# A change to a kernel

A Trainium2 kernel in raw Bass. Each change is traced through the code before it is run; then its result is given, and at the end why.

## The inputs

From the reference program:

~~~python
kernel_name = 'mk_gnn_preln_d2_gnn_r8_896af3'
_drawn_inputs = setup_inputs
def setup_inputs(seed: int=0):
    np.random.seed(seed)
    _w = jnp.asarray
    def _rec_inputs():
        import jax
        import jax.numpy as jnp
        _gk = jax.random.key(seed)
        x = -8.776e-05 + 1 * jax.random.normal(jax.random.fold_in(_gk, 1), (1250, 512), jnp.float32)
        _s = jax.random.randint(jax.random.fold_in(_gk, 2), (20000,), 0, 1250, jnp.int32)
        _d = jax.random.randint(jax.random.fold_in(_gk, 3), (20000,), 0, 1250, jnp.int32)
        _loop = jnp.arange(1250, dtype=jnp.int32)
        src = jnp.concatenate([_s, _d, _loop])
        dst = jnp.concatenate([_d, _s, _loop])
        _o = jnp.argsort(dst, stable=True)
        src = src[_o]
        dst = dst[_o]
        edge_weight = jax.random.uniform(jax.random.fold_in(_gk, 13), (41250,), jnp.float32, 0.0, 0.999998)
        return (x, src, dst, edge_weight)
    x, src, dst, edge_weight = _rec_inputs()
    def _L0_gnn_setup():
        import jax, jax.numpy as jnp
        import numpy as np
        N_NODES = 1250
        N_EDGES = 20000
        D_FEAT = 512
        OUT_CH = 512
        key = jax.random.key(seed)
        k1, k2, k3, k4 = jax.random.split(key, 4)
        x = jax.random.normal(k1, (N_NODES, D_FEAT), dtype=jnp.float32)
        edge_index = jax.random.randint(k2, (N_EDGES, 2), 0, N_NODES, dtype=jnp.int64)
        W = jax.random.normal(k3, (OUT_CH, 2 * D_FEAT), dtype=jnp.float32) / np.sqrt(2 * D_FEAT)
        b = jax.random.normal(k4, (OUT_CH,), dtype=jnp.float32) * 0.01
        return {'x': x, 'edge_index': edge_index, 'num_local_nodes': N_NODES, 'W': W, 'b': b}
    _L0_gnn_all = _L0_gnn_setup()
    _L0_gnn_in = {k: v for k, v in _L0_gnn_all.items() if k in ('W', 'b')}
    del _L0_gnn_all
    def _L1_gnn_setup():
        import jax, jax.numpy as jnp
        import numpy as np
        N_NODES = 12500
        N_EDGES = 50000
        IN_FT = 512
        OUT_FT = 512
        key = jax.random.key(seed)
        k_feat, k_ei, k_ew, k_w, k_a = jax.random.split(key, 5)
        feat = jax.random.normal(k_feat, (N_NODES, IN_FT), dtype=jnp.float32)
        edge_index = jax.random.randint(k_ei, (2, N_EDGES), 0, N_NODES, dtype=jnp.int64)
        edge_weight = jax.random.uniform(k_ew, (N_EDGES,), dtype=jnp.float32)
        bound = float(np.sqrt(6.0 / (IN_FT + OUT_FT)))
        W = jax.random.uniform(k_w, (OUT_FT, IN_FT), dtype=jnp.float32, minval=-bound, maxval=bound)
        alpha = jnp.array(0.25, dtype=jnp.float32)
        return {'feat': feat, 'edge_index': edge_index, 'edge_weight': edge_weight, 'num_nodes': N_NODES, 'W': W, 'alpha': alpha}
    _L1_gnn_all = _L1_gnn_setup()
    _L1_gnn_in = {k: v for k, v in _L1_gnn_all.items() if k in ('W', 'alpha')}
    del _L1_gnn_all
    return {'x': x, 'src': src, 'dst': dst, 'edge_weight': edge_weight, 'L0_gnn_W': _L0_gnn_in['W'], 'L0_gnn_b': _L0_gnn_in['b'], 'L1_gnn_W': _L1_gnn_in['W'], 'L1_gnn_alpha': _L1_gnn_in['alpha']}
def setup_inputs(seed=0):
    import zlib
    import numpy as np
    out = dict(_drawn_inputs(seed))
    spreads = {}
    factors = {'L0_gnn_b': 3.811}
    for name, (base, spread) in spreads.items():
        noise = np.random.default_rng([zlib.crc32(name.encode()), seed]).standard_normal(out[name].shape)
        drawn = base * np.exp(spread * noise) if base else spread * noise
        out[name] = jnp.asarray(drawn.astype(out[name].dtype))
    for name, factor in factors.items():
        out[name] = (out[name] * factor).astype(out[name].dtype)
    return out
~~~

## The kernel

This version passes the check below. Parts that the changes do not touch are left out, as marked.

~~~python
from contextlib import ExitStack
import concourse.bass as bass
from concourse import mybir
ALU = mybir.AluOpType
ACT = mybir.ActivationFunctionType
AX = mybir.AxisListType
F32 = mybir.dt.float32
F32R = mybir.dt.float32r
BF16 = mybir.dt.bfloat16
F16 = mybir.dt.float16
I32 = mybir.dt.int32
U16 = mybir.dt.uint16
# ... lines 13 to 17 left out
NBLK = N // BN
NBKT = NBLK * NBLK
EROWS = 125
ECOLS = E // EROWS
# ... lines 22 to 24 left out
PAIR = 2
# ... lines 26 to 31 left out
NT = MIXC + PURE
AGRP = MGRP + NGRP
# ... lines 34 to 41 left out
RING = 6
CHUNK = 66
NCHUNK = ECOLS // CHUNK
# ... lines 45 to 50 stand in the diff
FIRST = [sum(at < k for at, _ in PE_COLS) for k in range(NCHUNK + 1)]
ACT_BEFORE = [sum(KINDS[k][c] == "A" for k, c in PE_COLS[:q]) for q in range(len(PE_COLS))]
DVE_BEFORE = [sum(KINDS[k][c] == "V" for k, c in PE_COLS[:q]) for q in range(len(PE_COLS))]
# ... lines 54 to 56 left out
SPLIT = (slice(0, 112), slice(112, BN))
X_PARTS = (slice(0, 2), slice(2, NBLK))
BASES_AT, PREFIX_AT, PICK_AT, SLOTS_AT = 4, 9, 14, 30
COUNT_BACK, COPY_BACK = 7, 1
# ... lines 61 to 66 left out
KC = D // P
# ... lines 68 to 74 left out
def build(nc, x, src, dst, edge_weight, w0, b0, w1, alpha, out):
    rows_dram = nc.dram_tensor("edge_rows", [2, AGRP, GRP * P], BF16).ap()
    table_dram = nc.dram_tensor("edge_table", [1 + P * NT, TABLE_FIELDS], F32).ap()
    with ExitStack() as top:
        def sb(name, shape, dt, scope=top, side="left"):
            return scope.enter_context(nc.sbuf_tensor(name, shape, dt, side=side))
        def sem(name):
            return top.enter_context(nc.semaphore(name))
        S = sb("S", [P, NBLK, D], F32)
        ident = sb("ident", [P, P], F32)
# ... lines 85 to 95 left out
        with ExitStack() as digits:
            dig_s = sb("dig_s", [EROWS, NBLK, ECOLS], BF16, digits)
            dig_d = sb("dig_d", [EROWS, NBLK, ECOLS], BF16, digits)
# ... lines 99 to 105 left out
        with ExitStack() as early:
            w_in = sb("w_in", [P, KC, 2 * D], F32, early, "right")
            zeros = sb("zeros", [P, NT, TABLE_FIELDS], F32, early, "right")
            def early_sb(name, shape, dt):
                return sb(name, shape, dt, early, "right")
            ones = early_sb("ones", [P, P], F32)
            before = early_sb("before", [P, P], F32)
# ... lines 113 to 116 left out
            spread_sum = early_sb("spread_sum", [HCOLS * NBLK, NBLK, NBLK], F32)
            zt = early_sb("zt", [EROWS, NBKT], F32)
            tiles_of = early_sb("tiles_of", [EROWS, NBKT], F32)
            tiles_to = early_sb("tiles_to", [EROWS, NBKT], F32)
            tile_base = early_sb("tile_base", [EROWS, NBKT], F32)
            slot_base = early_sb("slot_base", [EROWS, NBKT], F32)
            both = early_sb("both", [EROWS, NMIX], F32)
# ... lines 124 to 132 stand in the diff
        scope_ab = ExitStack()
        a_hi = sb("a_hi", [BN, NBLK * D], F32R, scope_ab, "right")
        a_lo = sb("a_lo", [BN, NBLK * D], F32R, scope_ab, "right")
        b_hi = sb("b_hi", [BN, NBLK * D], F32R, scope_ab, "right")
        b_lo = sb("b_lo", [BN, NBLK * D], F32R, scope_ab, "right")
        with ExitStack() as scope:
            def sb1(name, shape, dt, where=scope):
                return sb(name, shape, dt, where)
# ... lines 141 to 153 left out
            with ExitStack() as ranks:
                hot = sb1("hot", [EROWS + 3, NBKT, CHUNK], BF16, ranks)
# ... lines 156 to 162 left out
            hot_room = sb1("hot_room", [P, NBKT * CHUNK], BF16)
            weight_all = raw[:, :, W_AT]
            iota = sb1("iota", [P, NT + 1], F32)
# ... lines 166 to 175 stand in the diff
            lane = sb1("lane", [EROWS, 2, CHUNK], F32)
            row_no = sb1("row_no", [EROWS, ECOLS], I32)
            mix_no = sb1("mix_no", [EROWS, ECOLS], F32)
            in_mix = sb1("in_mix", [EROWS, CHUNK], BF16)
            bkt_small = sb1("bkt_small", [NBKT, 8], F32)
            w0T = [sb1(f"w0T_{part}", [P, 2 * KC, D], F32R) for part in ("hi", "lo")]
# ... lines 182 to 184 left out
            h1T = [sb1(f"h1T_{part}", [P, KC, BN + 1], F32R) for part in ("hi", "lo")]
            sums = sb1("sums", [BN, 3, NBLK], F32)
            psum = scope.enter_context(nc.psum_tensor("psum1", [P, 8, 512], F32))
            code_ps = psum[:, 0, 0:NT]
            weight_ps = psum[:, 1, 0:NT]
# ... lines 190 to 198 stand in the diff
            dst_in = sem("dst_in")
            weight_in = sem("weight_in")
            x_in = [sem(f"x_in{part}") for part in range(2)]
            w_loaded = sem("w_loaded")
            small_in = sem("small_in")
            consts = sem("consts")
# ... lines 205 to 223 left out
            counted = sem("counted")
            count_out = sem("count_out")
# ... lines 226 to 230 left out
            upper_in = sem("upper_in")
            slot_bases = sem("slot_bases")
# ... lines 233 to 239 stand in the diff
            act_pieces = sem("act_pieces")
            dve_pieces = sem("dve_pieces")
# ... lines 242 to 263 left out
            with nc.Block() as block:
                @block.sync
                def _(sp):
                    for rows in SPLIT:
                        sp.dma_start(src_i[rows], src.rearrange("(p c) -> p c", p=EROWS)[rows]).then_inc(src_in, 16)
                    for part, blocks in enumerate(X_PARTS):
                        for rows in SPLIT:
                            sp.dma_start(S[rows, blocks], x.rearrange("(b p) d -> p b d", p=BN)[rows, blocks]).then_inc(x_in[part], 16)
                        if part == 0:
                            sp.dma_start(w_in[:], w0.rearrange("(o p) i -> p o i", p=P)).then_inc(w_loaded, 16)
                    sp.dma_start(bias_row[:], b0.rearrange("(a d) -> a d", a=1)).then_inc(small_in, 16)
                    sp.dma_start(alpha_t[:], alpha.rearrange("(a d) -> a d", a=1).to_broadcast([P, 1])).then_inc(small_in, 16)
                    sp.wait_ge(cleared, 1)
                    sp.dma_start(table_dram[1:1 + P * NT].rearrange("(p t) f -> p (t f)", p=P),
                                 zeros.rearrange("p t f -> p (t f)")).then_inc(cleared_dram, 16)
# ... lines 279 to 286 stand in the diff
                                         base_up.rearrange("s d c -> s (d c)")).then_inc(upper_in, 16)
                    for k in range(2):
                        sp.wait_ge(scattered[k], 16 * SENT[k])
                    sp.wait_ge(slots_ready, NCHUNK)
                    sp.dma_start(raw.rearrange("p t f -> p (t f)"),
                                 table_dram[1:1 + P * NT].rearrange("(p t) f -> p (t f)", p=P)).then_inc(table_in, 16)
                    sp.wait_ge(table_in, 16)
                    sp.wait_ge(small_in, 32)
                @block.gpsimd
                def _(pool):
                    steps = [0]
                    def own(ins):
                        steps[0] += 1
                        ins.then_inc(pool_own, 1)
                        pool.wait_ge(pool_own, steps[0])
                    pool.iota(iota[:], [[1, NT + 1]], base=0, channel_multiplier=0,
                              allow_small_or_imprecise_dtypes=True).then_inc(consts, 1)
                    own(pool.memset(ones[:], 1.0))
                    pool.affine_select(out=ident[:], in_=ones[:], compare_op=ALU.is_equal, fill=0.0, base=0,
                                       pattern=[[-1, P]], channel_multiplier=1).then_inc(consts, 1)
                    own(pool.affine_select(out=before[:], in_=ones[:], compare_op=ALU.is_gt, fill=0.0, base=0,
                                           pattern=[[1, P]], channel_multiplier=-1))
# ... lines 309 to 314 stand in the diff
                                  allow_small_or_imprecise_dtypes=True))
                    pool.iota(minus_no[:], [[0, 1]], base=-1, channel_multiplier=-1,
                              allow_small_or_imprecise_dtypes=True).then_inc(consts, 1)
                    pool.tensor_copy(ones_r[:], ones[0:2, :]).then_inc(ones_row_r, 1)
                    own(pool.memset(all_one, 1.0))
                    own(pool.tensor_scalar(t1, n_bkt, -(NBLK - 1) / 2, 1.0 / NBLK, ALU.add, ALU.mult))
# ... lines 321 to 325 left out
                    pool.tensor_scalar(dst_coef, src_start, -float(NBLK), 1.0, ALU.mult, ALU.add).then_inc(table_coef, 1)
# ... lines 327 to 353 left out
                def _(dve):
                    steps = [0]
                    def own(ins):
                        steps[0] += 1
                        ins.then_inc(vstep, 1)
                        dve.wait_ge(vstep, steps[0])
                    def hot_of_block(k, s):
                        cols = slice(k * CHUNK, (k + 1) * CHUNK)
                        dve.tensor_tensor(hot[0:EROWS, s * NBLK:(s + 1) * NBLK, :], dig_d[:, :, cols],
                                          dig_s[:, s, cols].unsqueeze(1).to_broadcast([EROWS, NBLK, CHUNK]),
                                          ALU.mult).then_inc(hot_made, 1)
                    def bases(k):
                        dve.wait_ge(count_out, k + 1)
                        if k > 0:
                            dve.wait_ge(carried, k)
                        dve.tensor_tensor_scan(counts.rearrange("s d c -> s (d c)"), keep.rearrange("s d c -> s (d c)"),
# ... lines 370 to 376 stand in the diff
                        dve.tensor_tensor(base_lo[:], counts[:, :, 0:CHUNK], base_hi[:], ALU.subtract).then_inc(base_rows, 1)
                        dve.wait_ge(base_rows, 2 * k + 2)
                        dve.tensor_copy(counts[:, :, 0], counts[:, :, CHUNK]).then_inc(carried, 1)
                    def pick(k, g):
# ... lines 381 to 390 stand in the diff
                    def slots(k):
                        cols = slice(k * CHUNK, (k + 1) * CHUNK)
                        quotient, upper, whole, after = (planes[:, i, :] for i in range(4))
                        tile, at = tile_no[:, k % 2, :], lane[:, k % 2, :]
                        dve.wait_ge(picked, (k + 1) * NPICK)
                        own(dve.tensor_reduce(slot[:], planes.rearrange("p b c -> p c b"), AX.X, ALU.add))
# ... lines 397 to 408 left out
                    def column(q):
# ... lines 410 to 418 left out
                        else:
                            shape = [EROWS, PIECES, TILE]
                            dve.scalar_tensor_tensor(out=lane_piece[r][:], in0=iota[0:EROWS, 0:TILE].unsqueeze(1).to_broadcast(shape),
                                                     scalar=lane[:, k % 2, at:at + 1],
                                                     in1=fields[:, c, PIECE_AT:PIECE_AT + PIECES].unsqueeze(2).to_broadcast(shape),
                                                     op0=ALU.is_equal, op1=ALU.mult).then_inc(dve_pieces, 1)
# ... lines 425 to 437 left out
                    for f, digit in enumerate((dig_s, dig_d)):
                        for v in range(NBLK):
                            dve.tensor_scalar(digit[:, v, :], blk[:, f, :], float(v), None, ALU.is_equal).then_inc(digits_ready, 1)
                    dve.wait_ge(consts, 2)
# ... lines 442 to 447 stand in the diff
                    pair_of = blk_a[:, 1, :]
                    own(dve.tensor_scalar(pair_of, blk[:, 1, :], -0.5, 0.5, ALU.add, ALU.mult))
                    own(dve.tensor_scalar(pair_of, pair_of, MAGIC, 1.0 - MAGIC, ALU.add, ALU.add))
                    dve.scalar_tensor_tensor(out=mix_no[:], in0=blk[:, 0, :], scalar=float(NBP), in1=pair_of, op0=ALU.mult, op1=ALU.add)
# ... lines 452 to 454 left out
                    own(dve.tensor_tensor(masked[:], hist_ps.rearrange("p (d c) -> p d c", d=NBLK),
                                          same_col[:].unsqueeze(1).to_broadcast(shape), ALU.mult))
                    own(dve.tensor_reduce(by_col[:], masked[:], AX.X, ALU.add))
                    shape = [HCOLS * NBLK, NBLK, NBLK]
                    dve.tensor_tensor(spread_sum[:], same_blk[:].unsqueeze(2).to_broadcast(shape),
# ... lines 460 to 466 stand in the diff
                    dve.tensor_scalar(zt_p[:, :, 0], total_p[:, :, 0], -(TILE - 1) / 2, 1.0 / TILE, ALU.add, ALU.mult)
                    own(dve.tensor_reduce(both[:], total_p, AX.X, ALU.add))
                    own(dve.tensor_scalar(zt_p[:, :, 1], both[:], (TILE - 1) / 2 - TILE, 1.0 / TILE, ALU.add, ALU.mult))
# ... lines 470 to 481 left out
                    own(dve.scalar_tensor_tensor(out=start, in0=pair_b, scalar=float(PAIR), in1=first_of_blk,
                                                 op0=ALU.mult, op1=ALU.subtract))
                    by_blk = tile_base.rearrange("p (s d) -> p s d", s=NBLK)
                    dve.tensor_tensor(by_blk, zt.rearrange("p (s d) -> p s d", s=NBLK),
                                      start.unsqueeze(2).to_broadcast([EROWS, NBLK, NBLK]), ALU.add).then_inc(base_ready, 1)
                    dve.wait_ge(base_ready, 1)
                    dve.tensor_scalar(slot_p[:, :, 0], base_p[:, :, 0], float(TILE), None, ALU.mult)
# ... lines 489 to 501 stand in the diff
                    upper_bits = local[:, 0, :]
                    own(dve.scalar_tensor_tensor(out=upper_bits, in0=node_f[:, 0, :], scalar=float(TILE), in1=node_f[:, 1, :],
                                                 op0=ALU.mult, op1=ALU.add))
                    own(dve.scalar_tensor_tensor(out=upper_bits, in0=blk[:, 0, :], scalar=-float(BN * TILE), in1=upper_bits,
                                                 op0=ALU.mult, op1=ALU.add))
# ... lines 507 to 510 left out
                    dve.tensor_scalar(fields[:].bitcast(I32)[:, :, CODE_AT], upper_bits, float(SHIFT_S * TILE + 1) - UPPER,
                                      65536.0, ALU.add, ALU.mult).then_inc(code_ready, 1)
# ... lines 513 to 520 left out
                    for k in range(NCHUNK):
                        for i in range(FIRST[k + 1] - FIRST[k]):
                            q = FIRST[k] + i
                            column(q)
                            if k == 0 and i == 1:
# ... lines 526 to 528 left out
                                dve.tensor_tensor(shift[0:BN, :], neg_mean[0:BN, :], rstd[0:BN, :], ALU.mult).then_inc(rstd_ready, 1)
                            b, stage = divmod(q - REST_AT, STEP)
                            if stage == 0 and 0 <= b < NBLK:
                                low_of_h(b)
# ... lines 533 to 540 stand in the diff
                                    if i == PICK_AT + g // 2 * 2:
                                        pick(k + 1, g)
                                if i == SLOTS_AT:
# ... lines 544 to 559 left out
                    own(dve.scalar_tensor_tensor(out=local_d[:, 0:MIXC], in0=odd[:], scalar=1.0, in1=local_d[:, 0:MIXC],
                                                 op0=ALU.add, op1=ALU.mult))
                    dve.tensor_scalar(local_o[:], local_d[:, 0:MIXC], -1.0, None, ALU.mult)
                @block.tensor
                def _(pe):
                    def count(k, cols):
                        for c in cols:
# ... lines 567 to 574 stand in the diff
                        n = k * NPICK + g
# ... lines 576 to 582 stand in the diff
                        pe.matmul(psum[0:EROWS, 3 + n % 3, 0:nb * CHUNK], before_b[0:EROWS + 3, 0:EROWS],
                                  hot[:, g * PICK:g * PICK + nb, :].rearrange("p b c -> p (b c)"),
                                  start=True, stop=True).then_inc(prefixed, 1)
                    def place(q):
# ... lines 587 to 592 left out
                        for f in range(PIECES):
                            mm = pe.matmul(code_ps if f == 0 else weight_ps, lane_piece[r][:, f, :], hot_tile[r][:],
                                           start=(q == 0 and f < 2), stop=True, skip_group_check=True)
                        mm.then_inc(placed, 1)
                    def turn_w(i):
                        if i >= 2:
                            pe.wait_ge(w_lo, i - 1)
                        for o in range(KC):
                            mm = pe.matmul(psum[:, 6 + i % 2, o * P:(o + 1) * P], w_in[:, o, i * P:(i + 1) * P], ident[:],
                                           start=(o == 0), stop=(o == KC - 1), skip_group_check=True)
                        mm.then_inc(w_ps, 1)
# ... lines 604 to 612 left out
                    def turn_h(b):
# ... lines 614 to 616 left out
                        for c in range(KC):
                            mm = pe.transpose(turn_ps[:, c, :], h1[:, c * P:(c + 1) * P], ident[0:BN, 0:BN])
                        mm.then_inc(h_ps, 1)
                    def product(b, m, c):
# ... lines 621 to 633 left out
                        mm = pe.matmul(ps, h1T[1][:, c, 0:BN], w0T[0][:, m * KC + c, :], start=False, stop=(c == KC - 1))
                        if c == KC - 1:
                            mm.then_inc(ab_ps, 1)
# ... lines 637 to 643 left out
                    for g in range(ECOLS // HCOLS):
                        cols = slice(g * HCOLS, (g + 1) * HCOLS)
                        mm = pe.matmul(hist_ps, by_group[:, g].rearrange("p s c -> p (s c)"), dig_d[:, :, cols],
                                       start=(g == 0), stop=(g == ECOLS // HCOLS - 1))
                    mm.then_inc(hist_done, 1)
# ... lines 649 to 664 left out
                    pe.wait_ge(count_out, 2)
                    for k in range(NCHUNK):
                        last = FIRST[k + 1] - FIRST[k] - 1
                        for i in range(last + 1):
# ... lines 669 to 679 left out
                            part = i - last + COUNT_BACK
# ... lines 681 to 685 left out
                            elif i == 6:
# ... lines 687 to 689 left out
                                pe.matmul(psum[0:1, 4, 0:PURE], all_one, started[:], start=True, stop=True)
                                pe.matmul(psum[0:1, 5, 0:PURE // PAIR], src_start, started[:, 0:PURE:PAIR],
                                          start=True, stop=True).then_inc(tables_ps, 1)
                @block.scalar
                def _(act):
                    def copy_counts(k):
# ... lines 696 to 709 stand in the diff
                            return
                        r = q % RING
                        c = k * CHUNK + at
                        act.wait_ge(col_hot, ACT_BEFORE[q] + 1)
                        for f in range(PIECES):
                            ins = act.activation(lane_piece[r][:, f, :], hot_lane[r][:], ACT.Copy,
                                                 scale=fields[:, c, PIECE_AT + f:PIECE_AT + f + 1])
                        ins.then_inc(act_pieces, 1)
# ... lines 718 to 720 left out
                    def out_of_psum(b, m, part, done):
                        act.copy((a_hi, b_hi, a_lo, b_lo)[2 * part + m][:, b * D:(b + 1) * D],
                                 psum[0:BN, AB_BANK[m], :]).then_inc(done, 1)
# ... lines 724 to 726 left out
                    act.wait_ge(consts, 3)
                    act.copy(ident_b[:], ident[:])
                    act.copy(before_b[:], before[:]).then_inc(act_own, 1)
                    act.mul(minus_ident[:], ident[:], -1.0).then_inc(act_own, 1)
                    for v in range(NBLK):
                        act.wait_ge(digits_ready, v + 1)
                        ins = act.copy(by_group[:, :, v, :], dig_s[:, v, :].rearrange("p (g c) -> p g c", c=HCOLS))
                    ins.then_inc(grouped, 1)
                    steps = [2]
                    def step(ins):
                        steps[0] += 1
                        ins.then_inc(act_own, 1)
# ... lines 739 to 747 left out
                    def turned_weights(pair):
                        for i in (2 * pair, 2 * pair + 1):
                            act.wait_ge(w_ps, i + 1)
                            act.copy(w0T[0][:, i, :], psum[:, 6 + i % 2, :]).then_inc(w_hi, 1)
                        for i in (2 * pair, 2 * pair + 1):
                            act.wait_ge(w_low, i + 1)
                            act.copy(w0T[1][:, i, :], psum[:, 6 + i % 2, :]).then_inc(w_lo, 1)
# ... lines 755 to 760 stand in the diff
                    act.activation(base_up.rearrange("s (q k) c -> s q (k c)", k=2),
                                   mix_at[:].unsqueeze(2).to_broadcast([NBLK, NBP, 2 * CHUNK]), ACT.Copy,
                                   bias=-float(MID_TILE) * UPPER, scale=UPPER).then_inc(upper_row, 1)
# ... lines 764 to 773 left out
                    for k in range(NCHUNK):
                        for i in range(FIRST[k + 1] - FIRST[k]):
# ... lines 776 to 779 left out
                            for b in range(NBLK):
# ... lines 781 to 785 left out
                                if stage == ROUND_AT:
                                    act.wait_ge(h_ps, b + 1)
                                    act.copy(h1T[0][:, :, 0:BN], turn_ps).then_inc(hT_hi, 1)
# ... lines 789 to 806 left out
        M = sb("M", [BN, NBKT, BN], F32, scope_m)
# ... lines 808 to 823 left out
        edge_ps = [psum_scope.enter_context(nc.psum_tensor(f"edge_ps{k}", [P, D], F32)) for k in range(GRP)]
        node_ps = [psum_scope.enter_context(nc.psum_tensor(f"node_ps{k}", [BN, D], F32)) for k in range(2)]
        m_ps = [psum_scope.enter_context(nc.psum_tensor(f"m_ps{h}", [BN, PAIR, 2, OHW], F32)) for h in range(2)]
# ... lines 827 to 862 left out
        psum = tail.enter_context(nc.psum_tensor("psum3", [P, 8, 512], F32))
# ... lines 864 to 893 left out
        with nc.Block() as block:
            @block.sync
            def _(sp):
                for f, row in enumerate((row_d, row_s)):
                    sp.wait_ge(rows_out, f + 1)
                    sp.dma_start(rows_dram[f], row[:]).then_inc(rows_stored[f], 16)
                for g in range(1, AGRP):
                    for f in range(2):
                        k = (g - 1) % SPREADS * 2 + f
                        if g == 1:
                            sp.wait_ge(rows_stored[f], 16)
                        if g == 2 and f == 0:
                            sp.wait_ge(first_spread, 2)
                        if g > SPREADS:
                            had = g - SPREADS
                            sp.wait_ge(squared, squares_before(had) + (f + 1 if had < NGRP else 3 - f))
                        at = row_of(g)
                        sp.dma_start(spread[k][:], rows_dram[f, at:at + 1, :].to_broadcast([BN, GRP * P])).then_inc(spread_in[k], 16)
                sp.wait_ge(edge_ready, PURE + NMIX)
                sp.dma_start(w1_in[:], w1.rearrange("(o p) i -> p o i", p=P)).then_inc(w1_loaded, 16)
                for b in range(NBLK):
                    sp.wait_ge(out_ready, b + 1)
                    for rows in SPLIT:
                        sp.dma_start(out[b * BN:(b + 1) * BN, :][rows], result[b % 2][rows]).then_inc(stored[b % 2], 16)
                for k in range(2):
                    sp.wait_ge(stored[k], 32 * (NBLK // 2))
            @block.gpsimd
            def _(pool):
# ... lines 922 to 927 left out
                def weigh(g, k, h, first=False):
# ... lines 929 to 932 left out
                    for f, part in enumerate((weight_h[:].bitcast(F32), weight_l)):
                        pool.tensor_tensor(hot_w[h][:, :, f, :], hot_d[k][:, 0, h * PAIR:(h + 1) * PAIR, :],
                                           part[:, bass.ds(g * GRP + (MIXC + h * PAIR), PAIR)].unsqueeze(2)
                                           .to_broadcast([P, PAIR, OHW]), ALU.mult).then_inc(hots_w, 1)
                def add_weights(g, h, first=False):
                    at = offsets(g, h)
                    pool.wait_ge(m_joined, g * 2 + h + 1)
                    for j in range(PAIR):
# ... lines 941 to 944 left out
                        part = M.rearrange("p b n -> p (b n)")[:, bass.ds(at[j], BN)]
                        pool.tensor_tensor(part, part, pair_w[h][:, j, 0, 0:BN], ALU.add).then_inc(m_added, 1)
# ... lines 947 to 959 left out
                def weigh_mixed(m):
# ... lines 961 to 968 left out
                    for f, part in enumerate((weight_h[:].bitcast(F32), weight_l)):
                        pool.tensor_tensor(hot_w[h][:, f], hot_d[(NGRP + u) % 2][:, :, j, :],
                                           part[:, m:m + 1].unsqueeze(2).to_broadcast([P, 2, OHW]), ALU.mult).then_inc(mix_weighed, 1)
# ... lines 972 to 977 left out
            def _(pe):
# ... lines 979 to 984 left out
                def weights(g, k, h, first=False):
# ... lines 986 to 988 left out
                    for j in range(PAIR):
                        mm = pe.matmul(m_ps[h][:, j], hot_s[k][:, h * PAIR + j, 0:BN], hot_w[h][:, j], start=True, stop=True)
                    mm.then_inc(m_ready, 1)
# ... lines 992 to 1027 left out
                for f, local in enumerate((local_d, local_s)):
                    for j in range(GRP):
                        mm = pe.transpose(edge_ps[f][0:AGRP, j * P:(j + 1) * P], local[:, j:NT:GRP], ident[:])
                    mm.then_inc(rows_ps, 1)
# ... lines 1032 to 1076 left out
                def weights_mixed(m):
# ... lines 1078 to 1084 left out
                    for f in range(2):
                        mm = pe.matmul(m_ps[h][:, 0], hot_s[k][:, j, 0:BN], hot_w[h][:, f], start=f == 0, stop=f == 1)
                    mm.then_inc(mix_ps, 1)
# ... lines 1088 to 1103 left out
                def turn_h(b):
# ... lines 1105 to 1107 left out
                    for c in range(KC):
                        mm = pe.transpose(psum[:, 4 + b % 2, c * BN:(c + 1) * BN], h2[b % 2][:, c * P:(c + 1) * P],
                                          ident[0:BN, 0:BN])
                    mm.then_inc(h2_ps, 1)
                def turn_w1(i):
                    for o in range(KC):
                        mm = pe.transpose(psum[:, i, o * P:(o + 1) * P], w1_in[:, o, i * P:(i + 1) * P], ident[:])
                    mm.then_inc(w1_ps, 1)
# ... lines 1116 to 1125 left out
                for b in range(NBLK):
# ... lines 1127 to 1133 left out
                    for c in range(KC):
                        if b == 0:
                            pe.wait_ge(w1_lo, c + 1)
                        mm = product(psum[0:BN, 6 + b % 2, :], [part[:, c, 0:BN] for part in h2T[b % 2]],
                                     [part[:, c, :] for part in w1T], c == 0, c == KC - 1)
                    mm.then_inc(g_ps, 1)
                for d in range(NBLK):
# ... lines 1141 to 1143 left out
                    for s in range(NBLK):
                        if d == 0:
                            pe.wait_ge(g_lo, s + 1)
                        mm = product(psum[0:BN, d % 8, :], [part[:, s, 0:BN] for part in M_d[d % 2]],
                                     [part[:, s, :] for part in G], s == 0, s == NBLK - 1)
                    mm.then_inc(out_ps, 1)
            @block.scalar
            def _(act):
# ... lines 1152 to 1157 left out
                def one_hot_of(n, hot):
                    act.wait_ge(squared, n)
                    act.activation(hot[:], square[:], ACT.Relu, bias=1.0, scale=-1.0).then_inc(turned, 1)
                def copy_weights(g, h, first=False):
# ... lines 1162 to 1164 left out
                    act.copy(pair_w[h][:], m_ps[h][:]).then_inc(m_copied, 1)
# ... lines 1166 to 1209 left out
                for f, row in enumerate((row_d, row_s)):
                    act.wait_ge(rows_ps, f + 1)
                    act.copy(row[:], edge_ps[f][0:AGRP, :]).then_inc(rows_out, 1)
# ... lines 1213 to 1231 left out
                def high_of_m(d):
                    act.copy(M_d[d % 2][0][:, :, 0:BN], blocks_of_m(d)).then_inc(m_hi, 1)
                def high_of_h2(b):
                    act.wait_ge(h2_ps, b + 1)
                    act.copy(h2T[b % 2][0][:, :, 0:BN],
                             psum[:, 4 + b % 2, 0:KC * BN].rearrange("p (c n) -> p c n", c=KC)).then_inc(h2_hi, 1)
                def high_of_w1(i):
                    act.wait_ge(w1_ps, i + 1)
                    act.copy(w1T[0][:, i, :], psum[:, i, :]).then_inc(w1_hi, 1)
# ... lines 1241 to 1253 left out
                for b in range(NBLK):
# ... lines 1255 to 1263 left out
                    if b >= 1:
                        act.wait_ge(g_ps, b)
                        act.copy(G[0][:, b - 1, :], psum[0:BN, 6 + (b - 1) % 2, :]).then_inc(g_hi, 1)
# ... lines 1267 to 1269 left out
                act.copy(G[0][:, NBLK - 1, :], psum[0:BN, 6 + (NBLK - 1) % 2, :]).then_inc(g_hi, 1)
# ... lines 1271 to 1275 left out
            def _(dve):
# ... lines 1277 to 1337 left out
                def rest(b):
# ... lines 1339 to 1342 left out
                    dve.scalar_tensor_tensor(out=shift[0:BN, lo:hi], in0=mv[:, lo:hi, 0], scalar=-1.0,
                                             in1=rstd[0:BN, lo:hi], op0=ALU.mult, op1=ALU.mult).then_inc(rstd3, 1)
# ... lines 1345 to 1442 left out
                for b in range(NBLK):
# ... lines 1444 to 1452 left out
                    dve.tensor_scalar(neg_part[:], o, 0.0, alpha_t[0:BN, :], ALU.min, ALU.mult).then_inc(out_step, 1)
# ... lines 1454 to 1476 left out
~~~

## The check

Each version is built for the chip and then run in the instruction-level simulator with its race detector on. The run must end, and the outputs must be finite and agree with the reference within bounds. A version can fail by a data race, a semaphore race, a deadlock, NaN or inf, wrong values, a read of memory that it has not written, or a refusal by the build. The simulator fills memory that was never written with NaN and refuses most reads of bytes that still belong to an earlier tile.

## Change 1, to the kernel above

~~~diff
--- before.py
+++ after.py
@@ -45,6 +45,9 @@
 PICK = 7
 NPICK = -(-NBKT // PICK)
 HCOLS = 11
+NHALF = NBLK // 2
+HALVES = (slice(0, NBLK), slice(32, 32 + NBLK))
+HPART = 32 + NBLK
 KINDS = ["AADADADADAVDADAADADADAADADADVADAD" * 2] * (NCHUNK - 1) + ["DAADVADADAV" * 6]
 PE_COLS = [(k, c) for k in range(NCHUNK) for c in range(CHUNK) if KINDS[k][c] != "D"]
 DMA_COLS = [(k, c) for k in range(NCHUNK) for c in range(CHUNK) if KINDS[k][c] == "D"]
@@ -124,9 +127,10 @@
             own_mix = early_sb("own_mix", [NBLK, NBLK, NBP], F32)
             mix_at = early_sb("mix_at", [NBLK, NBP], F32)
             base_up = early_sb("base_up", [NBLK, NBLK, CHUNK], BF16)
+            own_mask = early_sb("own_mask", [HPART, NBLK], F32)
             blk_small = early_sb("blk_small", [EROWS, 6, NBLK], F32)
             ones_row = early_sb("ones_row", [EROWS, NBKT], F32)
-            own_base = early_sb("own_base", [NBLK, NBLK, NBLK], F32)
+            own_base = early_sb("own_base", [HPART, NBLK, NBLK], F32)
             bias_row = early_sb("bias_row", [1, D], F32)
             bias_part = [sb(f"bias_{part}", [1, D], F32R, early, "right") for part in ("hi", "lo")]
             by_group = early_sb("by_group", [EROWS, ECOLS // HCOLS, NBLK, HCOLS], BF16)
@@ -166,10 +170,10 @@
             minus_ident = sb1("minus_ident", [P, P], F32R)
             ones_r = sb1("ones_r", [2, P], F32R)
             before_b = sb1("before_b", [P, P], BF16)
-            keep = sb1("keep", [NBLK, NBLK, CHUNK + 1], BF16)
-            counts = sb1("counts", [NBLK, NBLK, CHUNK + 1], F32)
-            base_hi = sb1("base_hi", [NBLK, NBLK, CHUNK], BF16)
-            base_lo = sb1("base_lo", [NBLK, NBLK, CHUNK], BF16)
+            keep = sb1("keep", [HPART, NHALF, CHUNK + 1], BF16)
+            counts = sb1("counts", [HPART, NHALF, CHUNK + 1], F32)
+            base_hi = sb1("base_hi", [HPART, NHALF, CHUNK], BF16)
+            base_lo = sb1("base_lo", [HPART, NHALF, CHUNK], BF16)
             planes = sb1("planes", [EROWS, PICK, CHUNK], F32)
             slot = sb1("slot", [EROWS, CHUNK], F32)
             tile_no = sb1("tile_no", [EROWS, 2, CHUNK], F32)
@@ -190,9 +194,8 @@
             hist_ps = psum[0:HCOLS * NBLK, 0, 0:HCOLS * NBLK]
             total_ps = psum[0:EROWS, 1, 0:NBKT]
             base_col_ps = psum[0:NBKT, 1, 128:129]
-            HALF = CHUNK // 2
-            def count_ps(k):
-                return [psum[0:NBLK, bank, 0:HALF * NBLK] for bank in ((0, 2) if k == 1 else (4, 5))]
+            def count_bank(k):
+                return 2 if k == 1 else 4
             turn_ps = psum[:, 2, 0:KC * BN].rearrange("p (c n) -> p c n", c=KC)
             AB_BANK = (7, 6)
             src_in = sem("src_in")
@@ -233,7 +236,6 @@
             rows_in = sem("rows_in")
             hot_made = sem("hot_made")
             prefixed = sem("prefixed")
-            planes_clear = sem("planes_clear")
             picked = sem("picked")
             slots_ready = sem("slots_ready")
             col_hot = sem("col_hot")
@@ -279,8 +281,9 @@
                     for k in range(NCHUNK):
                         for r, part in enumerate((base_hi, base_lo)):
                             sp.wait_ge(base_rows, 2 * k + r + 1)
-                            sp.dma_start(hot[EROWS + r:EROWS + r + 1].rearrange("p (s d) c -> p s (d c)", s=NBLK),
-                                         part.rearrange("s d c -> s (d c)")).then_inc(rows_in, 16)
+                            for h, own in enumerate(HALVES):
+                                sp.dma_start(hot[EROWS + r:EROWS + r + 1].rearrange("p (s h d) c -> p h s (d c)", s=NBLK, h=2)[:, h],
+                                             part[own].rearrange("s d c -> s (d c)")).then_inc(rows_in, 16)
                         if k == 0:
                             sp.wait_ge(upper_row, 1)
                             sp.dma_start(hot[EROWS + 2:EROWS + 3].rearrange("p (s d) c -> p s (d c)", s=NBLK),
@@ -309,6 +312,7 @@
                     pool.affine_select(out=before[:], in_=before[:], compare_op=ALU.is_gt, fill=1.0, base=EROWS,
                                        pattern=[[0, P]], channel_multiplier=-1).then_inc(consts, 1)
                     pool.memset(zeros[:], 0.0).then_inc(cleared, 1)
+                    pool.memset(counts[:], 0.0).then_inc(consts, 1)
                     own(pool.memset(keep[:], 1.0))
                     pool.memset(keep[:, :, 0], 0.0).then_inc(consts, 1)
                     own(pool.iota(n_bkt, [[0, 1]], base=0, channel_multiplier=1,
@@ -370,7 +374,7 @@
                                                counts.rearrange("s d c -> s (d c)"), 0.0, ALU.mult,
                                                ALU.add).then_inc(scan_step, 1)
                         if k > 0:
-                            dve.wait_ge(rows_in, 32 * k)
+                            dve.wait_ge(rows_in, 64 * k)
                         dve.wait_ge(scan_step, k + 1)
                         dve.tensor_copy(base_hi[:], counts[:, :, 0:CHUNK]).then_inc(base_rows, 1)
                         dve.wait_ge(base_rows, 2 * k + 1)
@@ -381,10 +385,12 @@
                         n = k * NPICK + g
                         nb = min(PICK, NBKT - g * PICK)
                         dve.wait_ge(prefixed, n + 1)
-                        if g > 0:
-                            dve.wait_ge(picked, n)
-                        else:
-                            dve.wait_ge(planes_clear, k + 1)
+                        if g == 0:
+                            dve.tensor_tensor(planes.rearrange("p b c -> p (b c)"),
+                                              hot[0:EROWS, 0:PICK, :].rearrange("p b c -> p (b c)"),
+                                              psum[0:EROWS, 3 + n % 3, 0:PICK * CHUNK], ALU.mult).then_inc(picked, 1)
+                            return
+                        dve.wait_ge(picked, n)
                         dve.copy_predicated(planes[:, 0:nb, :].rearrange("p b c -> p (b c)"),
                                             hot[0:EROWS, g * PICK:g * PICK + nb, :].rearrange("p b c -> p (b c)").bitcast(U16),
                                             psum[0:EROWS, 3 + n % 3, 0:nb * CHUNK]).then_inc(picked, 1)
@@ -442,6 +448,7 @@
                     by = ident[0:HCOLS * NBLK, 0:HCOLS * NBLK].rearrange("p (s c) -> p s c", s=NBLK)
                     dve.tensor_reduce(same_col[:], by.rearrange("p s c -> p c s"), AX.X, ALU.add).then_inc(dconst, 1)
                     dve.tensor_reduce(same_blk[:], by, AX.X, ALU.add).then_inc(dconst, 1)
+                    dve.tensor_tensor(own_mask[:], ident[0:HPART, HALVES[0]], ident[0:HPART, HALVES[1]], ALU.add)
                     dve.wait_ge(digits_ready, 2 * NBLK)
                     for s in range(5):
                         hot_of_block(0, s)
@@ -460,7 +467,6 @@
                                       by_col[:].unsqueeze(1).to_broadcast(shape), ALU.mult).then_inc(spread_done, 1)
                     hot_of_block(0, 5)
                     dve.tensor_copy(iota_h[:], iota[:, 0:P])
-                    dve.memset(planes[:], 0.0).then_inc(planes_clear, 1)
                     dve.wait_ge(totals, 1)
                     by_pair = [t.rearrange("p (q k) -> p q k", k=2) for t in (total_ps, zt, tiles_of, tile_base, slot_base)]
                     total_p, zt_p, tiles_p, base_p, slot_p = by_pair
@@ -489,13 +495,16 @@
                     dve.scalar_tensor_tensor(out=slot_p[:, :, 1], in0=base_p[:, :, 0], scalar=float(TILE),
                                              in1=total_p[:, :, 0], op0=ALU.mult, op1=ALU.add).then_inc(slot_bases, 1)
                     dve.wait_ge(slot_bases, 1)
-                    own(dve.tensor_tensor(own_base[:], slot_base.rearrange("p (s d) -> p s d", s=NBLK)[0:NBLK],
-                                          ident[0:NBLK, 0:NBLK].unsqueeze(2).to_broadcast([NBLK, NBLK, NBLK]), ALU.mult))
-                    own(dve.tensor_reduce(counts[:, :, 0], own_base.rearrange("p s d -> p d s"), AX.X, ALU.add))
+                    dve.wait_ge(consts, 6)
+                    own(dve.tensor_tensor(own_base[:], slot_base.rearrange("p (s d) -> p s d", s=NBLK)[0:HPART],
+                                          own_mask[:].unsqueeze(2).to_broadcast([HPART, NBLK, NBLK]), ALU.mult))
+                    for h, part in enumerate(HALVES):
+                        own(dve.tensor_reduce(counts[part, :, 0],
+                                              own_base[part, :, h * NHALF:(h + 1) * NHALF].rearrange("p s d -> p d s"),
+                                              AX.X, ALU.add))
                     own(dve.tensor_tensor(own_mix[:], base_p.rearrange("p (s q) k -> p s q k", s=NBLK)[0:NBLK, :, :, 1],
                                           ident[0:NBLK, 0:NBLK].unsqueeze(2).to_broadcast([NBLK, NBLK, NBP]), ALU.mult))
                     dve.tensor_reduce(mix_at[:], own_mix.rearrange("p s q -> p q s"), AX.X, ALU.add).then_inc(mix_bases, 1)
-                    dve.wait_ge(consts, 5)
                     bases(0)
                     for s in range(6, NBLK):
                         hot_of_block(0, s)
@@ -533,8 +542,6 @@
                             if k + 1 < NCHUNK:
                                 if i < NBLK:
                                     hot_of_block(k + 1, i)
-                                if i == NBLK:
-                                    dve.memset(planes[:], 0.0).then_inc(planes_clear, 1)
                                 if i == BASES_AT:
                                     bases(k + 1)
                                 for g in range(NPICK):
@@ -567,8 +574,9 @@
                             if c == 0 and k > 1:
                                 pe.wait_ge(picked, k * NPICK)
                             at = k * CHUNK + c
-                            mm = pe.matmul(count_ps(k)[c // HALF][:, (c % HALF) * NBLK:(c % HALF + 1) * NBLK],
-                                           dig_s[:, :, at], dig_d[:, :, at], start=True, stop=True)
+                            for h, own in enumerate(HALVES):
+                                mm = pe.matmul(psum[own, count_bank(k), c * NHALF:(c + 1) * NHALF],
+                                               dig_s[:, :, at], dig_d[:, h * NHALF:(h + 1) * NHALF, at], start=True, stop=True)
                         if CHUNK - 1 in cols:
                             mm.then_inc(counted, 1)
                     def prefix(k, g):
@@ -576,7 +584,7 @@
                         nb = min(PICK, NBKT - g * PICK)
                         if g == 0:
                             pe.wait_ge(hot_made, (k + 1) * NBLK)
-                            pe.wait_ge(rows_in, 32 * (k + 1))
+                            pe.wait_ge(rows_in, 64 * (k + 1))
                             pe.wait_ge(upper_in, 16)
                         if n >= 3:
                             pe.wait_ge(picked, n - 2)
@@ -696,14 +704,10 @@
                         act.wait_ge(counted, k + 1)
                         if k > 0:
                             act.wait_ge(carried, k)
-                        if k == 1:
-                            for h in range(2):
-                                ins = act.copy(counts[:, :, 1 + h * HALF:1 + (h + 1) * HALF],
-                                               count_ps(k)[h].rearrange("s (c d) -> s d c", d=NBLK))
-                            ins.then_inc(count_out, 1)
-                            return
-                        act.copy(counts[:, :, 1:CHUNK + 1].rearrange("s d (h c) -> s d h c", h=2),
-                                 psum[0:NBLK, 4:6, 0:HALF * NBLK].rearrange("s h (c d) -> s d h c", d=NBLK)).then_inc(count_out, 1)
+                        for own in HALVES:
+                            ins = act.copy(counts[own, :, 1:CHUNK + 1],
+                                           psum[own, count_bank(k), 0:CHUNK * NHALF].rearrange("s (c d) -> s d c", d=NHALF))
+                        ins.then_inc(count_out, 1)
                     def pieces(q):
                         k, at = PE_COLS[q]
                         if KINDS[k][at] != "A":
@@ -755,6 +759,7 @@
                     act.wait_ge(act_own, 2)
                     act.wait_ge(x_in[0], 32)
                     moments(range(2))
+                    act.wait_ge(consts, 4)
                     copy_counts(0)
                     turned_weights(0)
                     act.wait_ge(mix_bases, 1)
~~~

### Trace

1. The hunks in order.
   - Constants: `NHALF`, `HALVES`, `HPART`. With N = 1250 and BN = 125: NBLK = 10, NHALF = 5, HALVES = 0:10 and 32:42, HPART = 42. ECOLS = 41250/125 = 330 and CHUNK = 66, so NCHUNK = 5; NBKT = 100, NPICK = 15.
   - Early tiles: new `own_mask` [42,10]; `own_base` goes to 42 partitions.
   - `keep`, `counts`, `base_hi`, `base_lo`: 42 partitions, 5 d rows each.
   - `count_ps` becomes `count_bank`: bank 2 for k = 1, else bank 4.
   - Semaphore `planes_clear` removed.
   - sync: two row DMAs per part, so `rows_in` gains 64 per chunk.
   - Pool: `memset(counts)` adds one `consts`.
   - DVE `bases`: wait of 64*k. `pick`: g == 0 multiplies instead of a predicated copy.
   - DVE prologue: `own_mask` built, planes memset removed, base extraction halved, consts wait now 6 and earlier. Loop memset removed.
   - PE: `count` issues two matmuls per column; `prefix` waits 64*(k+1).
   - ACT: `copy_counts` by halves; a `consts` 4 wait.

2. Count matmul shapes. lhsT `dig_s[:, :, at]` is [125,10], rhs `dig_d[:, h*5:(h+1)*5, at]` is [125,5], out `psum[own, bank, c*5:(c+1)*5]` is [10,5]. c = 0 writes columns 0:5, c = 33 writes 165:170, c = 65 writes 325:330, which is under 512. The output start partitions 0 and 32 are legal column tiles by the Trainium skill's tensor engine page. Both matmuls use the same full row tile, so the row-tile hazard in one bank does not arise. `start=True` clears bits only, and nothing accumulates here, so finished columns keep their data.

3. Does `counted` cover both halves? The increment sits on the h = 1 matmul of c = 65. The tensor engine page states that matmuls complete in program order, so the increment implies h = 0 too.

4. Bank 4 against `prefix`, which uses banks 3 + n%3. Since 15%3 = 0, g = 0 uses bank 3 and g = 1 bank 4. For k = 0, count(0) fills bank 4, ACT copies it, `bases(0)` waits `count_out` 1, and `prefix(0, 0)` waits `rows_in` 64, which the DMAs reach only after both `base_rows`. For k = 2, `pe.wait_ge(picked, k * NPICK)` = 30 means chunk 1's picks (n = 15..29) have finished reading. k = 4 waits 60 in the same way. No conflict is left in that bank.

5. Bank 2 at k = 1 against `turn_ps`. `pe.wait_ge(count_out, 2)` stands before the column loop, so the copy out is complete before any `turn_h` called there. Bank 0 is now left free by count(1).

6. ACT copy: out `counts[own, :, 1:67]` is [10,5,66], in `"s (c d) -> s d c"` with d = 5 is [10,5,66]. `ins` is the second copy, and the ScalarE queue is strict FIFO, so `count_out` stands for both. Partitions start at 0 and 32 on both sides.

7. Are partitions 10..31 of `counts` ever NaN in the scan? They are read by `tensor_tensor_scan` over 42 partitions. The pool memset writes every byte of them first. `keep` is memset over its 42 partitions as well. DVE reaches the scan after `dve.wait_ge(consts, 6)`.

8. Recount `consts`: iota 1, ident 2, before 3, counts 4, keep column 5, minus_no 6. The old total was 5 and the old wait was 5, so the numbers agree. ACT's wait of 4 before `copy_counts(0)` puts the memset ahead of the copy; DVE's wait of 6 puts it ahead of the reduce into column 0. Could increment 4 arrive before 3? Both come from the Pool queue, which the skill gives as strict FIFO, though per Q7 core; an instruction completes when all eight cores have signalled, and each core signals in its own order, so 3 precedes 4. The earlier waits of 2 and 3 keep their meaning. Other `consts` waits in omitted lines cannot be checked.

9. Could the earlier consts wait deadlock? Pool's visible lines up to `minus_no` wait only on `pool_own`; nothing depends on DVE. ACT's wait of 4 depends on the same Pool prefix. No cycle.

10. `own_mask`: `ident[0:42, 0:10]` + `ident[0:42, 32:42]`. Row p has a 1 at s = p for p < 10, at s = p-32 for 32..41, zeros elsewhere. Both inputs start in partition quadrant 0. It is read after several `own(...)` waits on later DVE instructions, so its write has landed.

11. `own_base` = slot_base rows 0:42 times the mask, [42,10,10]. The mask on s keeps slot_base(s, all d). The reduce for h takes d in 5h..5h+4, `"p s d -> p d s"` over s, giving [10,5] into `counts[part, :, 0]`. Partition 32+s then holds bases for d = 5..9, matching the rhs halves. `slot_base` must hold the same row on partitions 32..41; its tile and `total_ps` are [EROWS, ...] and every printed operation spans all rows. The matmul that fills `total_ps` is left out.

12. Row DMA: `hot[125+r]` is [1,100,66]; `"p (s h d) c -> p h s (d c)"` with s = 10, h = 2 gives d = 5, and `[:, h]` is [1,10,330], start offset h*330, step 660. Source `part[own]` is [10,330]. Bucket s*10+5h+d receives partition 32h+s, d: correct. The destination stays in one partition. The sync function has no helper called `own`, so the loop name shadows nothing; in PE and ACT it is local to `count` and `copy_counts`.

13. `rows_in`: 4 DMAs of 16 per chunk. Chunk 0 ends at 64, chunk 4 at 320. Can chunk k+1 contribute to the wait for 64*(k+1)? Its DMAs need `base_rows` 2(k+1)+1, and DVE makes that only after waiting 64*(k+1). So a full count has one source. The same wait guards `base_hi` and then `base_lo` against overwriting under a DMA.

14. `hot` rows 125 and 126 rewritten while `prefix(k)` still reads? `bases(k+1)` runs at i = 4 of loop k, after DVE has passed all picks of chunk k, each behind `prefixed`. Ordered.

15. `pick` g = 0: nb = 7, so all of `planes` [125,7,66] is written. in0 is SBUF bf16, in1 PSUM fp32: only one PSUM tensor input, fp32 output in SBUF. `hot` is a product of equality results, 0 or 1, so the product is the prefix value or zero. Does an unselected product become NaN? The matmul inputs are `hot` rows 0..127, with rows 125..127 behind `rows_in` and `upper_in`, all finite.

16. Waits lost with `planes_clear`: it ordered clear before pick. Now g = 0 is itself the first write, and g = 1 waits `picked` n, so it sees it. Does g = 0 overwrite planes still used by `slots(k)`? `slots` runs at i = 30 of the previous loop on DVE, whose queue is FIFO, and column work with own waits lies between; the old memset at i = 10 came sooner than i = 14. The last bucket group g = 14 has nb = 2 and is unchanged.

17. Memory: the left side shrinks by roughly 3.3 KB; `own_mask` adds 40 bytes on the right, whose bytes `a_hi` and its companions reuse. Their first write needs a product of `h1T`, whose low part DVE makes in the column loop, after the last read of `own_mask`. `keep` is 670 bytes; if tiles were packed to the byte, fp32 `counts` could start off alignment, but the printed memory rules pad SBUF tiles to 32 bytes.

18. Weighing. No fault was found. The riskiest new access is the scan over partitions 10..31 of `counts`, closed by `pool.memset(counts[:], 0.0).then_inc(consts, 1)` with `dve.wait_ge(consts, 6)` and ACT's `consts` 4. Next is the matmul output at partition 32, a legal column tile. Left-out lines that wait on `consts` or fill `total_ps` are the remaining uncertainty. The forecast is a pass.

Verdict before the run: it passes the check (chance of passing: 86 in 100).

### Result

The version passed the check.

## Why change 1 passed

A near version failed with a data race:

~~~text
RaceCondition: Single-core race (core 0)
WRITE(counts) without proper synchronization with prior op WRITE(counts) which is Pool instruction #12, but this WRITE is only synchronized with Pool instructions through #10.
Prior Instruction I-113 :  PL Memset out=[dt.float32@counts_set:[[335, 42], [1, 335]]] mode=Const constant=0  update:S[consts]++1
Current Instruction I-3870 : ACT TensorCopy wait:S[counted]>=1 out=[dt.float32@counts_set+1:[[335, 10], [67, 5], [1, 66]]] in=[dt.float32@psum1_set+2048:[[4096, 10], [1, 5], [5, 66]]] 
~~~

From that version to this one:

~~~diff
--- before.py
+++ after.py
@@ -496,4 +496,5 @@
                                              in1=total_p[:, :, 0], op0=ALU.mult, op1=ALU.add).then_inc(slot_bases, 1)
                     dve.wait_ge(slot_bases, 1)
+                    dve.wait_ge(consts, 6)
                     own(dve.tensor_tensor(own_base[:], slot_base.rearrange("p (s d) -> p s d", s=NBLK)[0:HPART],
                                           own_mask[:].unsqueeze(2).to_broadcast([HPART, NBLK, NBLK]), ALU.mult))
@@ -505,5 +506,4 @@
                                           ident[0:NBLK, 0:NBLK].unsqueeze(2).to_broadcast([NBLK, NBLK, NBP]), ALU.mult))
                     dve.tensor_reduce(mix_at[:], own_mix.rearrange("p s q -> p q s"), AX.X, ALU.add).then_inc(mix_bases, 1)
-                    dve.wait_ge(consts, 6)
                     bases(0)
                     for s in range(6, NBLK):
@@ -760,4 +760,5 @@
                     act.wait_ge(x_in[0], 32)
                     moments(range(2))
+                    act.wait_ge(consts, 4)
                     copy_counts(0)
                     turned_weights(0)
~~~

`counts` is now scanned over 42 partitions while only 0:10 and 32:42 receive counts, so Pool clears it with `pool.memset(counts[:], 0.0).then_inc(consts, 1)`, the fourth `consts` increment. That clear must precede both partial writers.

ACT's only earlier printed `consts` wait is `act.wait_ge(consts, 3)`. The near version lacked `act.wait_ge(consts, 4)`, and its message pairs the Pool Memset I-113 (Pool #12) with the ACT TensorCopy I-3870. ACT was synchronized only through Pool #10, which is likely the `before` select that gives the third increment. The copy also waited on `counted`, but the message shows that this did not cover the memset.

On DVE, the near version put `dve.wait_ge(consts, 6)` after the reduce into `counts[part, :, 0]`. The last printed wait before it is 2. That was likely a second race on the same buffer, but the message does not name it. The passing version puts the wait of 6 before the `own_base` multiply, ahead of the reduce and of the scan.

The rule comes from the message: two writes of the same bytes by different engines need synchronization that covers the earlier one, here a semaphore wait. On a chip, a late memset would zero copied counts or bases; not run.

The trace in hindsight. The forecast was right. Step 8 decided it: it recounts `consts` as six and places ACT's wait of 4 before the copy and DVE's wait of 6 before the column 0 reduce, the lines that the near version lacked or had too late. Step 7 adds the unwritten partitions.

Step 17 is false where it says "the printed memory rules pad SBUF tiles to 32 bytes": that padding is stated for Tile pools, and this kernel allocates with `nc.sbuf_tensor`. The build and the run settle its alignment doubt for the simulator.

Step 16 leans on "column work with own waits", mostly left out; the printed `own(dve.tensor_reduce(slot[:], planes.rearrange("p b c -> p c b"), AX.X, ALU.add))` already waits for that read of `planes`. It does not cover the scratch use of `planes` in `slots` (`quotient, upper, whole, after`), whose instructions are left out; for the simulator the run settles it. Step 11 rested on the unseen fill of `total_ps`; the passing values settle it.

To carry over. When a change adds a whole-buffer clear on one engine so that unused partitions are defined, check for each engine that later writes part of that buffer that its wait counts up to the clear's increment and stands before its first write.
